# A change to a kernel

A Trainium2 kernel in raw Bass. Each change is traced through the code before it is run; then its result is given, and at the end why.

## The inputs

The reference program's inputs, by name, type and shape:

~~~text
x: float32 [64, 128, 256]
ctx_1024: float32 [64, 128, 256]
L0_xattn_Wq: float32 [256, 16]
L0_xattn_bq: float32 [16]
L0_xattn_Wout: float32 [256, 256]
L0_xattn_bout: float32 [256]
L0_ffn_w_gate: float32 [704, 256]
L0_ffn_w_up: float32 [704, 256]
L0_ffn_w_down: float32 [256, 704]
~~~

## The kernel

This version passes the check below. Parts that the changes do not touch are left out, as marked.

~~~python
from contextlib import ExitStack
import concourse.bass as bass
from concourse import mybir
ALU = mybir.AluOpType
ACT = mybir.ActivationFunctionType
AX = mybir.AxisListType
RMAX = bass.bass_isa.ReduceOp.max
F32 = mybir.dt.float32
F16 = mybir.dt.float16
BF16 = mybir.dt.bfloat16
U16 = mybir.dt.uint16
U32 = mybir.dt.uint32
P = 128
B, L, D = 64, 128, 256
DH = 16
HEADS = D // DH
FF = 704
K_TOP = 12
BLK = 16
NBX = D // BLK
NBH = FF // BLK
ROWS8 = L // HEADS
LN_EPS = 1e-5
KC = D // P
DCH = 2 * FF // P
LOCH = (FF + P - 1) // P
HALF = FF - (LOCH - 1) * P
UP = 1.0 + 2.0 ** -23
DOWN = 1.0 - 2.0 ** -23
SIXTH = UP / 6.0
TINY = 1e-12
# ... lines 32 to 34 left out
STICKY = 1.0 + 2.0 ** -9
GRID_SCALE, GRID_FLOOR = 512.0, 768.0
X_SCALE = 2.0 ** 11
W_TILES = 8
STEPS_A = B // W_TILES
UNITS = W_TILES // 2
GU_CH = 2 * FF // P
SEGS = [(256 * c, 256 * min(2, GU_CH - c)) for c in range(0, GU_CH, 2)] + [(256 * GU_CH + FF * j, FF) for j in range(2)]
WCOLS = 256 * GU_CH + 2 * FF
NP = B // 2
IH = BLK // 2
RUN_H, RUN_X = 2 * NBH, 2 * NBX
K_H, K_Q, K_S, K_W, K_R = 3, 5, 2, 7, 3
NS = 2 * (NBH + NBX)
SC0 = -2
FIRST, END = -6, NP + 3
N_PIECES = sum((n + RUN_H - 1) // P - n // P + 1 for n in range(0, 2 * FF, RUN_H))
def need(eng, sem, count):
    if not isinstance(count, int) or count > 0:
        eng.wait_ge(sem, count)
def high_half(ap):
    return ap.bitcast(U16).rearrange("p (n two) -> p n two", two=2)[:, :, 1]
def build(nc, x, ctx, wq, bq, wout, bout, w_gate, w_up, w_down, out):
    es = ExitStack()
    with es:
        def sb(name, shape, dt=F32):
            return es.enter_context(nc.sbuf_tensor(name, shape, dt))
        def sem(name):
            return es.enter_context(nc.semaphore(name))
        g_dram = nc.dram_tensor("g_scratch", [P, 2 * P], F32, kind="Internal").ap()
        w_dram = nc.dram_tensor("w_scratch", [P, 2 * P], F32, kind="Internal").ap()
        a_dram = nc.dram_tensor("a_scratch", [B * ROWS8, D], F32, kind="Internal").ap()
        xs = sb("xs", [P, B, D])
        ident = sb("ident", [P, P])
        ident16 = sb("ident16", [P, P], F16)
# ... lines 70 to 79 left out
        dT_hi = sb("dT_hi", [P, DCH, D], F16)
        dT_lo = sb("dT_lo", [P, LOCH, D], F16)
# ... lines 82 to 91 left out
        inv_out = sb("inv_out", [P, 1])
# ... lines 93 to 101 left out
        a_xT = sb("a_xT", [P, 2, 4, P])
# ... lines 103 to 126 left out
        h_sl, x_sl = sl[:, 0:RUN_H], sl[:, RUN_H:NS]
# ... lines 128 to 134 left out
        attn = w_raw[:, 2 * FF:2 * FF + 4 * D].rearrange("p (a n) -> p a n", a=2)
        xn = w_raw[:, 2 * FF + 4 * D:2 * FF + 6 * D]
        y_x = sb("y_x", [P, 2 * D])
        ctx16 = ctx_sb[:, :, :, :].rearrange("p a t d -> p (a t d)").bitcast(F16)
        hq = ctx16[:, 0:8 * FF].rearrange("p (a t n) -> p a t n", a=2, t=2)
        xq = ctx16[:, 8 * FF:8 * FF + 8 * D].rearrange("p (a t w n) -> p a t w n", a=2, t=2, w=2)
        e1 = sb("e1", [P, 8, P], F16)
        e2 = sb("e2", [P, 2, 7, P], F16)
        ps = es.enter_context(nc.psum_tensor("ps", [P, 8, 512], F32))
        def bank(k):
            return ps[:, k, :]
        def bank16(k):
            return ps[:, k, :].bitcast(F16).rearrange("p (c n) -> p c n", n=P)
        s = {n: sem(n) for n in (
            "w_loaded", "small_loaded", "in_loaded0", "in_loaded1", "attn_loaded0", "attn_loaded1",
            "stored", "consts", "w_steps", "w_pool", "w_lo", "w_hi", "w_tr", "w_ev",
            "stats", "pool_a", "xn_a", "trx", "trc", "evx", "evc", "proj", "qk_ev", "qk_tr", "qkT_ev", "v_kept",
            "g_done", "g_ev", "g_io", "t_steps", "t_pe", "t_exp", "t_io", "a_io",
            "x1_done", "st_steps", "pool_st", "xn_ready", "x_max", "x_sc", "sc_steps", "sl", "x_abs", "x_trunc", "x4_steps", "lox",
            "h_steps", "h_sc", "h_abs", "h_trunc", "h4_steps", "loh", "o_done",
            "tb1", "tb2", "ev1", "ev2", "gate_done", "gu_done", "sil_done", "d_done")}
        in_loaded = [s["in_loaded0"], s["in_loaded1"]]
        attn_loaded = [s["attn_loaded0"], s["attn_loaded1"]]
        def pairs(eng, step, lo, hi, n0, n1):
            for i in range(lo, 2 * n0):
                step(i, i % 2)
            with eng.Fori(n0, n1) as n:
                step(n * 2, 0)
                step(n * 2 + 1, 1)
            for i in range(2 * n1, hi):
                step(i, i % 2)
        def on(i, lo, hi):
            return not isinstance(i, int) or lo <= i < hi
        def gu_out(i):
            p = i % 2
            return ps[:, 3 * p:3 * p + 3, :].rearrange("p k n -> p (k n)")
        def chunks_of(w, g):
            o, n = SEGS[g]
            r = RUN_H if n == FF else RUN_X
            return w[:, o:o + n].rearrange("p (c ih r) -> p c ih r", ih=IH, r=r)
        def runs_of(w, g):
            o, n = SEGS[g]
            r = RUN_H if n == FF else RUN_X
            return w[:, FF * (g % 2):FF * (g % 2) + n].rearrange("p (ih c r) -> p c ih r", ih=IH, r=r)
        def pair_ok(n):
            return 0 <= n < NP
        def tile_ok(i):
            return 0 <= i < B
        def scaled(st):
            h, x = pair_ok(st - 1), pair_ok(st + 2)
            return (0 if h else RUN_H, NS if x else RUN_H) if h or x else None
        FILLS = []
# ... lines 187 to 194 left out
        EARLY = 5
# ... lines 196 to 211 left out
        SEG_AT = {(0, 0): 0, (0, 2): 1, (1, 0): 2, (1, 2): 3, (6, 0): 4, (6, 2): 5, (7, 0): 6, (7, 1): 7}
        LOOP_A = (1, STEPS_A // 2)
        LOOP_B = (3, 29)
        block = es.enter_context(nc.Block())
        @block.sync
        def _(sp):
            def load(i, p):
                if on(i, 2, STEPS_A):
                    sp.wait_ge(s["trc"], (i - 1) * UNITS)
                sp.dma_start(xs[:, bass.ds(i * W_TILES, W_TILES), :],
                             x[bass.ds(i * W_TILES, W_TILES)].rearrange("b l d -> l b d")).then_inc(in_loaded[p], 16)
                sp.dma_start(ctx_sb[:, p], ctx[bass.ds(i * W_TILES, W_TILES)].rearrange("b l d -> l b d")
                             ).then_inc(in_loaded[p], 16)
            load(0, 0)
            for m, w in enumerate((w_gate, w_up)):
                for ih in range(IH):
                    n0 = m * FF + ih * RUN_H
                    at = n0
                    while at < n0 + RUN_H:
                        c = at // P
                        n = min(P * (c + 1), n0 + RUN_H) - at
                        row = (at - n0) // 2 * BLK + 2 * ih
                        src = bass.AP(w.tensor, row * D, [[BLK * D, n // 2], [D, 2], [1, D]])
                        sp.dma_start(w_raw[at - P * c:at - P * c + n, D * c:D * (c + 1)], src).then_inc(s["w_loaded"], 16)
                        at += n
            down_v = w_raw[:, 256 * GU_CH:WCOLS].rearrange("p (c n) -> p c n", n=FF)
            sp.dma_start(down_v, w_down.rearrange("(c p) n -> p c n", p=P)).then_inc(s["w_loaded"], 16)
            sp.dma_start(wq_sb[:, :, :], wq.rearrange("(c p) n -> p c n", p=P)).then_inc(s["small_loaded"], 16)
            sp.dma_start(bq_bc[:, :], bq.rearrange("(a n) -> a n", a=1).broadcast_to([P, DH])
                         ).then_inc(s["small_loaded"], 16)
            sp.dma_start(bout_bc[:, :], bout.rearrange("(a n) -> a n", a=1).broadcast_to([P, D])
                         ).then_inc(s["small_loaded"], 16)
            sp.dma_start(wout_sb[:, :, :], wout.rearrange("(c p) n -> p c n", p=P)).then_inc(s["small_loaded"], 16)
            load(1, 1)
            with sp.Fori(*LOOP_A) as n:
                load(n * 2, 0)
                load(n * 2 + 1, 1)
            sp.wait_ge(s["g_ev"], 2)
            sp.dma_start(g_dram, g2[:, :, :].rearrange("p a n -> p (a n)")).then_inc(s["g_io"], 16)
            sp.wait_ge(s["g_io"], 16)
            sp.dma_start(dg[:, :], bass.AP(g_dram.tensor, 0, [[2 * P + 1, P], [1, P]])).then_inc(s["g_io"], 16)
            sp.wait_ge(s["t_steps"], 11)
            sp.dma_start(w_dram, w2[:, :, :].rearrange("p a n -> p (a n)")).then_inc(s["t_io"], 16)
            sp.wait_ge(s["t_io"], 16)
            sp.dma_start(cT[:, :], bass.AP(w_dram.tensor, P, [[2 * P - 1, P], [1, P]])).then_inc(s["t_io"], 16)
            sp.wait_ge(s["t_steps"], 16)
            sp.dma_start(a_dram.rearrange("(g p) n -> p g n", p=P), a_sb[:, :, :]).then_inc(s["a_io"], 16)
            sp.wait_ge(s["a_io"], 16)
            def load_attn(n):
                if n >= 2:
                    sp.wait_ge(s["x1_done"], n - 1)
                for t in range(2):
                    row = (2 * n + t) * ROWS8 * D
                    sp.dma_start(attn[:, n % 2, t * D:(t + 1) * D], bass.AP(a_dram.tensor, row, [[0, HEADS], [D, ROWS8], [1, D]])
                                 ).then_inc(attn_loaded[n % 2], 16)
            def store(i):
                sp.wait_ge(s["o_done"], i + 1)
                sp.dma_start(out[i], xs[:, i, :]).then_inc(s["stored"], 16)
            for st in range(FIRST, END):
                if pair_ok(st + 6):
                    load_attn(st + 6)
                for i in (2 * st - 5, 2 * st - 4):
                    if tile_ok(i):
                        store(i)
            sp.wait_ge(s["stored"], 16 * B)
        @block.gpsimd
        def _(pool):
            pool.memset(ident[:], 0.0).then_inc(s["consts"], 1)
            pool.memset(ones[:], 1.0).then_inc(s["consts"], 1)
            pool.memset(zeros[:], 0.0).then_inc(s["consts"], 1)
# ... lines 282 to 288 left out
            pool.wait_ge(s["consts"], 5)
            pool.tensor_copy(ident16[:], ident[:]).then_inc(s["consts"], 1)
            def w_lo(g):
                pool.wait_ge(s["w_hi"], g + 1)
                pool.tensor_tensor(chunks_of(w_q[1], g), runs_of(hb, g), chunks_of(w_q[0], g), ALU.subtract
                                   ).then_inc(s["w_lo"], 1)
            def rstd(mv, ve, r, nmr, width, done, base):
                pool.tensor_tensor(nmr, mv[..., 0], neg_one[:, 0:width], ALU.mult)
                pool.tensor_tensor(ve, mv[..., 1], eps_sb[:, 0:width], ALU.add).then_inc(done, 1)
                pool.wait_ge(done, base + 1)
                pool.tensor_tensor(r, ve, neg_half[:, 0:width], ALU.pow).then_inc(done, 1)
                pool.wait_ge(done, base + 2)
                pool.tensor_tensor(nmr, nmr, r, ALU.mult).then_inc(done, 1)
            def step_a(i, p):
                pool.wait_ge(s["stats"], 2 * (i + 1))
                if on(i, 2, STEPS_A):
                    pool.wait_ge(s["xn_a"], UNITS * (i - 1))
                rstd(a_mv[:, p], a_ve[:, p], a_r[:, p], a_nmr[:, p], W_TILES, s["pool_a"], 3 * i)
            def keep_v(i, p):
                pool.wait_ge(s["qk_ev"], i + 1)
                pool.tensor_copy(v_all[:, bass.ds(i, 1), :], qk[:, p, 1:2, :]).then_inc(s["v_kept"], 1)
# ... lines 310 to 331 left out
            for st in range(FIRST, END):
                j, xa, a, b = st - 1, st + 2, st + 5, st + 4
                if scaled(st):
                    n0, n1 = scaled(st)
                    need(pool, s["h_sc"], 2 * min(j + 1, NP))
                    need(pool, s["x_sc"], 2 * min(xa + 1, NP))
                    need(pool, s["loh"], j)
                    need(pool, s["lox"], min(xa, NP))
                    pool.tensor_tensor(sl[:, n0:n1], bm[:, 3, n0:n1],
                                       sh[:, 2 * n0:2 * n1].rearrange("p (b two) -> p b two", two=2)[:, :, 0],
                                       ALU.subtract).then_inc(s["sl"], 1)
                if pair_ok(j):
                    pool.wait_ge(s["h4_steps"], K_Q * (j + 1))
                    pool.wait_ge(s["sl"], st - SC0 + 1)
                    need(pool, s["tb2"], 2 * st + 1 if j >= 2 else 0)
                    for t in range(2):
                        last = pool.tensor_tensor(
                            hq[:, j % 2, t, FF:2 * FF].rearrange("p (ih b il) -> p ih b il", ih=IH, il=2),
                            h_c[:, :].bitcast(F16).rearrange("p (ih t b il) -> p t ih b il", ih=IH, t=2, il=2)[:, t],
                            h_sl[:, t * NBH:(t + 1) * NBH].unsqueeze(1).unsqueeze(3).broadcast_to([P, IH, NBH, 2]), ALU.mult)
                    last.then_inc(s["loh"], 1)
                if pair_ok(xa):
                    pool.wait_ge(s["x4_steps"], K_Q * (xa + 1))
                    pool.wait_ge(s["sl"], st - SC0 + 1)
                    need(pool, s["tb2"], 2 * st + 2 if xa >= 2 else 0)
                    for t in range(2):
                        last = pool.tensor_tensor(
                            xq[:, xa % 2, t, 1, :].rearrange("p (ih b il) -> p ih b il", ih=IH, il=2),
                            x_c[:, :].bitcast(F16).rearrange("p (ih t b il) -> p t ih b il", ih=IH, t=2, il=2)[:, t],
                            x_sl[:, t * NBX:(t + 1) * NBX].unsqueeze(1).unsqueeze(3).broadcast_to([P, IH, NBX, 2]), ALU.mult)
                    last.then_inc(s["lox"], 1)
                if pair_ok(a):
                    pool.wait_ge(attn_loaded[a % 2], 32 * (a // 2 + 1))
                    x1 = xs[:, 2 * a:2 * a + 2, :].rearrange("p t n -> p (t n)")
                    pool.tensor_tensor(x1, x1, attn[:, a % 2, :], ALU.add).then_inc(s["x1_done"], 1)
                if pair_ok(b):
                    pool.wait_ge(s["st_steps"], K_S * (b + 1))
# ... lines 369 to 371 left out
        def _(act):
            def w_hi(g):
                act.wait_ge(s["w_steps"], 7 + K_W * (g + 1))
                act.activation(chunks_of(w_q[0], g), runs_of(hb, g), ACT.Copy).then_inc(s["w_hi"], 1)
            def step_a(i, p):
                for u in range(UNITS):
# ... lines 378 to 390 left out
            def evac_x(m, p):
                act.wait_ge(s["trx"], m + 1)
                need(act, s["proj"], m - 1)
                act.activation(a_xT[:, p].rearrange("p c n -> p (c n)"), bank(p), ACT.Copy).then_inc(s["evx"], 1)
            pairs(act, step_a, 0, STEPS_A, LOOP_A[0], LOOP_A[1] - 1)
            evac_x(4 * STEPS_A - 1, 1)
            w_hi(len(SEGS) - 1)
            act.wait_ge(s["g_done"], STEPS_A)
            act.activation(g2[:, 0, :], bank(7)[:, 0:P], ACT.Copy).then_inc(s["g_ev"], 1)
            act.activation(g2[:, 1, :], bank(7)[:, 0:P], ACT.Copy).then_inc(s["g_ev"], 1)
            evacuate_weights(act, range(EARLY))
            act.wait_ge(s["t_steps"], 7)
# ... lines 403 to 405 left out
            def scales(n0, n1, factor, done):
                act.activation(bm[:, 3, n0:n1], bm[:, 1, n0:n1], ACT.Copy, scale=factor).then_inc(done, 1)
                act.activation(sh[:, 2 * n0:2 * n1].rearrange("p (b two) -> p b two", two=2),
                               bm[:, 1, n0:n1].unsqueeze(2).broadcast_to([P, n1 - n0, 2]), ACT.Copy, scale=factor
                               ).then_inc(done, 1)
            def split(t, c, y, abs_done, done):
                top = high_half(y[:, :]).bitcast(BF16)
                act.activation(c[:, :].bitcast(BF16), top, ACT.Abs, scale=GRID_SCALE).then_inc(abs_done, 1)
                act.activation(t[:, :].bitcast(F16), top, ACT.Copy, scale=STICKY).then_inc(done, 1)
            def ev1(i):
                act.wait_ge(s["tb1"], i - 3)
                act.activation(e1[:, :, :], bank16(6), ACT.Copy).then_inc(s["ev1"], 1)
            def ev2(i):
                c0, c1 = (0 if tile_ok(i - 4) else 3), (7 if tile_ok(i + 1) else 3)
                act.wait_ge(s["tb2"], i + 2)
                act.activation(e2[:, i % 2, c0:c1, :], bank16(6)[:, c0:c1, :], ACT.Copy).then_inc(s["ev2"], 1)
            def silu(i):
                act.wait_ge(s["gate_done"], i + 1)
                act.activation(sil[:, i % 2, :], gu_out(i)[:, 0:FF], ACT.Silu, scale=inv_gu[:, 0:1]).then_inc(s["sil_done"], 1)
            for st in range(FIRST, END):
                j, xa, xb = st - 1, st + 2, st + 3
                if tile_ok(2 * st - 4):
                    ev1(2 * st)
                if scaled(st):
                    act.wait_ge(s["sc_steps"], 2 * (st - SC0) + 1)
                    need(act, s["sl"], st - SC0)
                if pair_ok(j):
                    need(act, s["h4_steps"], K_Q * j)
                    scales(0, RUN_H, h_fac[:, 0:1], s["h_sc"])
                if pair_ok(xa):
                    need(act, s["x4_steps"], K_Q * xa)
                    scales(RUN_H, NS, X_SCALE * DOWN, s["x_sc"])
                    act.wait_ge(s["x4_steps"], K_Q * xa + 1)
                    need(act, s["lox"], xa)
                    split(x_t, x_c, y_x, s["x_abs"], s["x_trunc"])
                if tile_ok(2 * st - 4) or tile_ok(2 * st + 1):
                    ev2(2 * st)
                if pair_ok(j):
                    act.wait_ge(s["h4_steps"], K_Q * j + 1)
                    need(act, s["loh"], j)
                    split(h_t, h_c, y_h, s["h_abs"], s["h_trunc"])
                if tile_ok(2 * st):
                    silu(2 * st)
                if tile_ok(2 * st - 3):
                    ev1(2 * st + 1)
                if pair_ok(xb):
                    act.wait_ge(s["pool_st"], K_R * (xb + 1))
                    need(act, s["x4_steps"], K_Q * (xb - 1) + 1)
                    for t in range(2):
                        last = act.activation(xn[:, t * D:(t + 1) * D], xs[:, 2 * xb + t, :], ACT.Identity,
                                              scale=s_r[:, xb % 2, t:t + 1], bias=s_nmr[:, xb % 2, t:t + 1])
                    last.then_inc(s["xn_ready"], 1)
                if tile_ok(2 * st + 1):
                    silu(2 * st + 1)
                if tile_ok(2 * st - 3) or tile_ok(2 * st + 2):
                    ev2(2 * st + 1)
        @block.tensor
        def _(pe):
            pe.wait_ge(s["consts"], 6)
            pe.wait_ge(s["small_loaded"], 64)
            def project(m, p):
                u = p % UNITS
                for which, src, moved in ((0, a_xT, s["evx"]), (1, a_cT, s["evc"])):
                    pe.wait_ge(moved, m + 1)
                    for t in range(2):
                        col = which * P + (2 * u + t) * DH
                        for c in range(KC):
                            last = pe.matmul(bank(4 + p // UNITS)[:, col:col + DH], src[:, u % 2, 2 * t + c, :],
                                             wq_sb[:, c, :], start=(c == 0), stop=(c == KC - 1))
                last.then_inc(s["proj"], 1)
            def step_a(i, p):
                for u in range(UNITS):
# ... lines 478 to 485 left out
                    if u == 0:
                        pe.wait_ge(in_loaded[p], 32 * (i // 2 + 1) if isinstance(i, int) else 16 * (i - p) + 32)
                    need(pe, s["evc"], n - 1)
                    for t in range(2):
# ... lines 490 to 503 left out
            def transpose_qk(i, p):
                pe.wait_ge(s["qk_ev"], i + 1)
                for w in range(2):
                    last = pe.transpose(bank(6)[:, w * P:(w + 1) * P], qk[:, p, w, :], ident[:, :])
                last.then_inc(s["qk_tr"], 1)
            def add_g(i, first, final):
                pe.wait_ge(s["qkT_ev"], i + 1)
                pe.matmul(bank(7)[:, 0:P], qkT[:, 1, :], qkT[:, 0, :], start=first, stop=final).then_inc(s["g_done"], 1)
# ... lines 512 to 546 left out
            pe.wait_ge(s["qkT_ev"], STEPS_A)
            pe.matmul(bank(4)[:, 0:P], ones[:, :], dg[:, :], start=True, stop=True).then_inc(s["t_pe"], 1)
            for f in range(EARLY, len(FILLS)):
                transpose_weights(f)
# ... lines 551 to 559 left out
                    last = pe.matmul(bank(6 + g // 2)[:, (g % 2) * D:(g % 2 + 1) * D], v_rows[:, P * g:P * (g + 1), h],
                                     wp[:, h, :], start=(h == 0), stop=(h == 1))
                last.then_inc(s["t_pe"], 1)
            def gu_bank(i, k):
                n0, n1 = 512 * k, min(512 * (k + 1), 2 * FF)
                dst = gu_out(i)[:, n0:n1]
                xt = e2[:, (i + 1) % 2, 3:7, :]
                for c in range(KC):
                    pe.matmul(dst, xt[:, c, :], guT[0][:, c, n0:n1], start=(c == 0), stop=False)
                    pe.matmul(dst, xt[:, c, :], guT[1][:, c, n0:n1], start=False, stop=False)
                    last = pe.matmul(dst, xt[:, KC + c, :], guT[0][:, c, n0:n1], start=False, stop=(c == KC - 1))
                return last
            def down(i):
                j = i - 4
                dst = bank(7)[:, (j % 2) * D:(j % 2 + 1) * D]
                pe.wait_ge(s["ev1"], i - 3)
                need(pe, s["o_done"], j)
                for c in range(DCH):
                    if c == 8:
                        pe.wait_ge(s["ev2"], i + 2)
                    ht = e1[:, c, :] if c < 8 else e2[:, i % 2, c - 8, :]
                    last = pe.matmul(dst, ht, dT_hi[:, c, :], start=(c == 0), stop=(c == DCH - 1))
                    if c < LOCH:
                        pe.matmul(dst, ht, dT_lo[:, c, :], start=False, stop=False)
                last.then_inc(s["d_done"], 1)
            pe.wait_ge(s["t_steps"], 16)
            pe.wait_ge(s["w_ev"], len(FILLS))
            for i in range(-1, B + 4):
                st, t, j, a = i // 2, i % 2, i - 4, i + 1
                if tile_ok(j):
                    pe.wait_ge(s["loh"], j // 2 + 1)
                    pe.wait_ge(s["h4_steps"], K_Q * (j // 2 + 1))
                    need(pe, s["ev2"], i + 1)
                    for k in range(8):
                        last = pe.transpose(bank16(6)[:, k, :], hq[:, (j // 2) % 2, j % 2, k * P:(k + 1) * P], ident16[:, :])
                    last.then_inc(s["tb1"], 1)
                if tile_ok(i):
                    pe.wait_ge(s["ev2"], i + 1)
                    need(pe, s["h_steps"], K_H * ((i - 2) // 2) + 1 + i % 2 if i >= 2 else 0)
                    gu_bank(i, 0)
                    gu_bank(i, 1).then_inc(s["gate_done"], 1)
                if tile_ok(j):
                    pe.wait_ge(s["ev1"], i - 3)
                    for k in range(8, DCH):
                        last = pe.transpose(bank16(6)[:, k - 8, :], hq[:, (j // 2) % 2, j % 2, k * P:(k + 1) * P], ident16[:, :])
                else:
                    need(pe, s["ev2"], i + 1)
                if tile_ok(a):
                    pe.wait_ge(s["lox"], a // 2 + 1)
                    pe.wait_ge(s["x4_steps"], K_Q * (a // 2 + 1))
                    for k in range(4):
                        last = pe.transpose(bank16(6)[:, 3 + k, :],
                                            xq[:, (a // 2) % 2, a % 2, k // 2, (k % 2) * P:(k % 2 + 1) * P], ident16[:, :])
                if tile_ok(j) or tile_ok(a):
                    last.then_inc(s["tb2"], 1)
                if tile_ok(i):
                    gu_bank(i, 2).then_inc(s["gu_done"], 1)
                if tile_ok(j):
                    down(i)
        @block.vector
        def _(dve):
            ws, n_gu = s["w_steps"], 256 * GU_CH // BLK
            def anchor(c):
                return dve.tensor_scalar(c.bitcast(BF16), c.bitcast(BF16), GRID_FLOOR, None, ALU.max)
            def offset(c, t):
                return dve.tensor_tensor(t.bitcast(F16), c.bitcast(BF16), t.bitcast(F16), ALU.subtract)
            def grid(c, t):
                return dve.tensor_tensor(c.bitcast(F16), c.bitcast(BF16), t.bitcast(F16), ALU.subtract)
            def w_segment(g):
# ... lines 629 to 634 left out
                dve.tensor_tensor(y.rearrange(runs, ih=IH, il=2),
                                  w_raw[:, o:o + n].rearrange("p (b ih il) -> p ih b il", ih=IH, il=2),
                                  w_rs[:, b0:b0 + nb].unsqueeze(1).unsqueeze(3).broadcast_to(shape), ALU.mult).then_inc(ws, 1)
                if g == 0:
                    dve.wait_ge(ws, at + 1)
# ... lines 640 to 654 left out
                dve.tensor_tensor(hb[:, FF * (g % 2):FF * (g % 2) + n].rearrange(runs, ih=IH, il=2),
                                  t.bitcast(BF16).rearrange(runs, ih=IH, il=2),
                                  w_s[:, b0:b0 + nb].unsqueeze(1).unsqueeze(3).broadcast_to(shape), ALU.mult).then_inc(ws, 1)
            def stats_a(i, p, t0, t1):
                if t0 == 0:
                    dve.wait_ge(in_loaded[p], 32 * (i // 2 + 1) if isinstance(i, int) else 16 * (i - p) + 32)
                    need(dve, s["pool_a"], 3 * (i - 1))
                    dve.nop(nofuse=True)
# ... lines 663 to 671 left out
            def evac_qk(i, p):
                dve.wait_ge(s["proj"], UNITS * (i + 1))
                need(dve, s["v_kept"], i - 1)
                need(dve, s["qk_tr"], i - 1)
                dve.tensor_tensor(qk[:, p].rearrange("p w (t d) -> p (w t) d", d=DH),
                                  bank(4 + p)[:, 0:2 * P].rearrange("p (t d) -> p t d", d=DH),
                                  bq_bc[:, :].unsqueeze(1).broadcast_to([P, 2 * W_TILES, DH]), ALU.add
                                  ).then_inc(s["qk_ev"], 1)
            def evac_qkT(i):
                dve.wait_ge(s["qk_tr"], i + 1)
                need(dve, s["g_done"], i)
                dve.tensor_copy(qkT[:, :, :].rearrange("p w n -> p (w n)"), bank(6)[:, 0:2 * P]).then_inc(s["qkT_ev"], 1)
# ... lines 684 to 723 left out
            dve.tensor_scalar(h_fac[:, 0:1], h_tmp[:, 0:1], DOWN, None, ALU.mult)
            dve.tensor_scalar(inv_out[:, :], w_inv[:, 1:2], h_tmp[:, 1:2], None, ALU.mult).then_inc(ws, 1)
            ts = s["t_steps"]
            big = 3.0e38
            dve.wait_ge(s["t_pe"], 1)
            dve.tensor_scalar(corr[:, 0, 0:P], bank(4)[:, 0:P], 1.0 / (B * DH), None, ALU.mult).then_inc(ts, 1)
            dve.memset(corr[:, 1, P:P + 4], big)
            dve.wait_ge(ts, 1)
# ... lines 732 to 739 left out
            dve.tensor_scalar(wexp[:, 1, :], corr[:, 2, 0:P], -big, None, ALU.is_equal).then_inc(ts, 1)
            dve.tensor_scalar(nmx[:, :], top[:, 0, 0:1], -1.0, None, ALU.mult).then_inc(ts, 1)
            dve.wait_ge(s["t_exp"], 1)
            dve.wait_ge(ts, 7)
            dve.tensor_tensor(wexp[:, 2, :], wexp[:, 0, :], wexp[:, 1, :], ALU.mult).then_inc(ts, 1)
            dve.wait_ge(ts, 8)
            dve.tensor_reduce(tsum[:, 0:1], wexp[:, 2, :], AX.X, ALU.add).then_inc(ts, 1)
# ... lines 747 to 749 left out
            dve.tensor_scalar(w2[:, 0, :], wexp[:, 2, :], tsum[:, 1:2], None, ALU.mult)
            dve.tensor_scalar(w2[:, 1, :], wexp[:, 2, :], tsum[:, 1:2], None, ALU.mult).then_inc(ts, 1)
            dve.wait_ge(s["t_pe"], 2)
            dve.tensor_copy(wp[:, :, :].rearrange("p h n -> p (h n)"), bank(5)).then_inc(ts, 1)
            for g in range(4):
                dve.wait_ge(s["t_pe"], 3 + g + (1 if g % 2 == 0 else 0))
                dve.tensor_tensor(a_sb[:, g, :], bank(6 + g // 2)[:, (g % 2) * D:(g % 2 + 1) * D], bout_bc[:, :],
                                  ALU.add).then_inc(ts, 1)
            hs, sc, h4, x4, stp = s["h_steps"], s["sc_steps"], s["h4_steps"], s["x4_steps"], s["st_steps"]
            runs = "p (ih b il) -> p ih b il"
            def gate_up(i):
                dve.wait_ge(s["sil_done"], i + 1)
                dve.wait_ge(s["gu_done"], i + 1)
                h_v = hb[:, :].rearrange("p (ih t r) -> p t ih r", ih=IH, t=2)[:, i % 2]
                split = "p (ih r) -> p ih r"
                dve.scalar_tensor_tensor(out=h_v, in0=gu_out(i)[:, FF:2 * FF].rearrange(split, ih=IH), scalar=inv_gu[:, 0:1],
                                         in1=sil[:, i % 2, :].rearrange(split, ih=IH), op0=ALU.mult, op1=ALU.mult
                                         ).then_inc(hs, 1)
            def residual(i):
                dve.wait_ge(s["d_done"], i + 1)
                dve.scalar_tensor_tensor(out=xs[:, i, :], in0=bank(7)[:, (i % 2) * D:(i % 2 + 1) * D], scalar=inv_out[:, 0:1],
                                         in1=xs[:, i, :], op0=ALU.mult, op1=ALU.add).then_inc(s["o_done"], 1)
            for st in range(FIRST, END):
                j, xa, b = st - 1, st + 2, st + 4
                has_h, has_x, has_st = pair_ok(j), pair_ok(xa), pair_ok(b)
                if has_h:
                    gate_up(2 * j + 1)
                if tile_ok(2 * st - 5):
                    residual(2 * st - 5)
                if has_h:
                    dve.wait_ge(hs, K_H * j + 2)
                    dve.tensor_reduce(bm[:, 0, 0:RUN_H], hb[:, :].rearrange("p (ih b il) -> p b ih il", ih=IH, il=2), AX.XY,
                                      ALU.max, apply_absolute_value=True).then_inc(hs, 1)
                if has_x:
                    dve.wait_ge(s["xn_ready"], xa + 1)
                    dve.tensor_reduce(bm[:, 0, RUN_H:NS], xn.rearrange("p (b i) -> p b i", i=BLK), AX.X, ALU.max,
                                      apply_absolute_value=True).then_inc(s["x_max"], 1)
                if scaled(st):
# ... lines 788 to 791 left out
                    need(dve, s["x_sc"], 2 * min(xa, NP))
                    dve.tensor_scalar(bm[:, 1, n0:n1], bm[:, 0, n0:n1], SIXTH, TINY, ALU.mult, ALU.max).then_inc(sc, 1)
                    dve.wait_ge(sc, 2 * (st - SC0) + 1)
                    dve.reciprocal(bm[:, 2, n0:n1], bm[:, 1, n0:n1]).then_inc(sc, 1)
# ... lines 796 to 807 left out
                if has_x:
                    dve.wait_ge(s["x_abs"], xa + 1)
                    anchor(x_c[:, :]).then_inc(x4, 1)
                    dve.wait_ge(s["x_trunc"], xa + 1)
                    dve.wait_ge(x4, K_Q * xa + 2)
                    offset(x_c[:, :], x_t[:, :]).then_inc(x4, 1)
                    dve.wait_ge(x4, K_Q * xa + 3)
                    grid(x_c[:, :], x_t[:, :]).then_inc(x4, 1)
                    dve.wait_ge(x4, K_Q * xa + 4)
                    dve.wait_ge(s["x_sc"], 2 * (xa + 1))
                    need(dve, s["tb2"], 2 * st + 2 if xa >= 2 else 0)
                    dve.tensor_tensor(xq[:, xa % 2, :, 0, :].rearrange("p t (ih r) -> p ih t r", ih=IH),
                                      x_c[:, :].bitcast(F16).rearrange("p (ih t r) -> p ih t r", ih=IH, t=2),
                                      x_sh.rearrange("p (t r) -> p t r", t=2).unsqueeze(1).broadcast_to([P, IH, 2, RUN_X]),
                                      ALU.mult).then_inc(x4, 1)
                if has_st:
                    dve.wait_ge(s["x1_done"], b + 1)
                    dve.nop(nofuse=True)
                    for t in range(2):
                        last = dve.bn_stats(s_bst[:, b % 2, t, :], xs[:, 2 * b + t, :])
                    last.then_inc(stp, 1)
                if has_h:
                    dve.wait_ge(s["h_abs"], j + 1)
                    anchor(h_c[:, :]).then_inc(h4, 1)
                if tile_ok(2 * st - 4):
                    residual(2 * st - 4)
                if has_h:
                    dve.wait_ge(s["h_trunc"], j + 1)
                    dve.wait_ge(h4, K_Q * j + 2)
                    offset(h_c[:, :], h_t[:, :]).then_inc(h4, 1)
                    dve.wait_ge(h4, K_Q * j + 3)
                    grid(h_c[:, :], h_t[:, :]).then_inc(h4, 1)
                    dve.wait_ge(h4, K_Q * j + 4)
                    dve.wait_ge(s["h_sc"], 2 * (j + 1))
                    need(dve, s["tb2"], 2 * st + 1 if j >= 2 else 0)
                    dve.tensor_tensor(hq[:, j % 2, :, 0:FF].rearrange("p t (ih r) -> p ih t r", ih=IH),
                                      h_c[:, :].bitcast(F16).rearrange("p (ih t r) -> p ih t r", ih=IH, t=2),
                                      h_sh.rearrange("p (t r) -> p t r", t=2).unsqueeze(1).broadcast_to([P, IH, 2, RUN_H]),
                                      ALU.mult).then_inc(h4, 1)
                if tile_ok(2 * st):
                    gate_up(2 * st)
# ... lines 849 to 855 left out
_INS = ['x', 'ctx_1024', 'L0_xattn_Wq', 'L0_xattn_bq', 'L0_xattn_Wout', 'L0_xattn_bout', 'L0_ffn_w_gate',
        'L0_ffn_w_up', 'L0_ffn_w_down']
def kernel(**inputs):
# ... lines 859 to 864 left out
    for name in _INS:
        a = _np.ascontiguousarray(inputs[name])
        arrays[f"in_{name}_dram"] = a
        args.append(nc.dram_tensor(f"in_{name}_dram", a.shape, _mybir.dt.from_np(a.dtype), kind="ExternalInput").ap())
    args.append(nc.dram_tensor("out_0_dram", (B, L, D), _mybir.dt.float32, kind="ExternalOutput").ap())
# ... lines 870 to 873 left out
~~~

## The check

Each version is built for the chip and then run in the instruction-level simulator with its race detector on. The run must end, and the outputs must be finite and agree with the reference within bounds. A version can fail by a data race, a semaphore race, a deadlock, NaN or inf, wrong values, a read of memory that it has not written, or a refusal by the build. The simulator fills memory that was never written with NaN and refuses most reads of bytes that still belong to an earlier tile.

## Change 1, to the kernel above

~~~diff
--- before.py
+++ after.py
@@ -47,7 +47,8 @@
 K_H, K_Q, K_S, K_W, K_R = 3, 5, 2, 7, 3
 NS = 2 * (NBH + NBX)
 SC0 = -2
-FIRST, END = -6, NP + 3
+FIRST, END = -6, NP + 4
+LAG = 6
 N_PIECES = sum((n + RUN_H - 1) // P - n // P + 1 for n in range(0, 2 * FF, RUN_H))
 def need(eng, sem, count):
     if not isinstance(count, int) or count > 0:
@@ -138,8 +139,8 @@
         ctx16 = ctx_sb[:, :, :, :].rearrange("p a t d -> p (a t d)").bitcast(F16)
         hq = ctx16[:, 0:8 * FF].rearrange("p (a t n) -> p a t n", a=2, t=2)
         xq = ctx16[:, 8 * FF:8 * FF + 8 * D].rearrange("p (a t w n) -> p a t w n", a=2, t=2, w=2)
-        e1 = sb("e1", [P, 8, P], F16)
-        e2 = sb("e2", [P, 2, 7, P], F16)
+        hqT = sb("hqT", [P, 4, DCH, P], F16)
+        xqT = a_xT[:, :, :, :].rearrange("p a c n -> p (a c n)").bitcast(F16).rearrange("p (a c n) -> p a c n", a=2, n=P)
         ps = es.enter_context(nc.psum_tensor("ps", [P, 8, 512], F32))
         def bank(k):
             return ps[:, k, :]
@@ -152,7 +153,7 @@
             "g_done", "g_ev", "g_io", "t_steps", "t_pe", "t_exp", "t_io", "a_io",
             "x1_done", "st_steps", "pool_st", "xn_ready", "x_max", "x_sc", "sc_steps", "sl", "x_abs", "x_trunc", "x4_steps", "lox",
             "h_steps", "h_sc", "h_abs", "h_trunc", "h4_steps", "loh", "o_done",
-            "tb1", "tb2", "ev1", "ev2", "gate_done", "gu_done", "sil_done", "d_done")}
+            "hT", "xT", "gate_done", "gu_done", "sil_done", "d_done")}
         in_loaded = [s["in_loaded0"], s["in_loaded1"]]
         attn_loaded = [s["attn_loaded0"], s["attn_loaded1"]]
         def pairs(eng, step, lo, hi, n0, n1):
@@ -258,21 +259,38 @@
             sp.dma_start(a_dram.rearrange("(g p) n -> p g n", p=P), a_sb[:, :, :]).then_inc(s["a_io"], 16)
             sp.wait_ge(s["a_io"], 16)
             def load_attn(n):
-                if n >= 2:
-                    sp.wait_ge(s["x1_done"], n - 1)
+                need(sp, s["x1_done"], n - 1)
                 for t in range(2):
                     row = (2 * n + t) * ROWS8 * D
                     sp.dma_start(attn[:, n % 2, t * D:(t + 1) * D], bass.AP(a_dram.tensor, row, [[0, HEADS], [D, ROWS8], [1, D]])
                                  ).then_inc(attn_loaded[n % 2], 16)
+            def turn_h(i):
+                sp.wait_ge(s["loh"], i + 1)
+                sp.wait_ge(s["h4_steps"], K_Q * (i // 2 + 1))
+                need(sp, s["d_done"], i - 3)
+                sp.dma_start_transpose(hqT[:, i % 4, :, :], hq[:, (i // 2) % 2, i % 2, :]).then_inc(s["hT"], 16)
+            def turn_x(n):
+                sp.wait_ge(s["lox"], n + 1)
+                sp.wait_ge(s["x4_steps"], K_Q * (n + 1))
+                need(sp, s["gu_done"], 2 * (n - 1))
+                sp.dma_start_transpose(xqT[:, n % 2, :, :], xq[:, n % 2].rearrange("p t w n -> p (t w n)")).then_inc(s["xT"], 16)
             def store(i):
                 sp.wait_ge(s["o_done"], i + 1)
                 sp.dma_start(out[i], xs[:, i, :]).then_inc(s["stored"], 16)
+            load_attn(0)
+            load_attn(1)
             for st in range(FIRST, END):
-                if pair_ok(st + 6):
+                if tile_ok(2 * st - LAG - 1):
+                    store(2 * st - LAG - 1)
+                if pair_ok(st - 2):
+                    turn_h(2 * st - 4)
+                    turn_h(2 * st - 3)
+                if pair_ok(st + 1):
+                    turn_x(st + 1)
+                if pair_ok(st + 6) and st + 6 >= 2:
                     load_attn(st + 6)
-                for i in (2 * st - 5, 2 * st - 4):
-                    if tile_ok(i):
-                        store(i)
+                if tile_ok(2 * st - LAG):
+                    store(2 * st - LAG)
             sp.wait_ge(s["stored"], 16 * B)
         @block.gpsimd
         def _(pool):
@@ -335,7 +353,7 @@
                     n0, n1 = scaled(st)
                     need(pool, s["h_sc"], 2 * min(j + 1, NP))
                     need(pool, s["x_sc"], 2 * min(xa + 1, NP))
-                    need(pool, s["loh"], j)
+                    need(pool, s["loh"], 2 * j)
                     need(pool, s["lox"], min(xa, NP))
                     pool.tensor_tensor(sl[:, n0:n1], bm[:, 3, n0:n1],
                                        sh[:, 2 * n0:2 * n1].rearrange("p (b two) -> p b two", two=2)[:, :, 0],
@@ -343,17 +361,17 @@
                 if pair_ok(j):
                     pool.wait_ge(s["h4_steps"], K_Q * (j + 1))
                     pool.wait_ge(s["sl"], st - SC0 + 1)
-                    need(pool, s["tb2"], 2 * st + 1 if j >= 2 else 0)
+                    need(pool, s["hT"], 32 * (j - 1))
                     for t in range(2):
-                        last = pool.tensor_tensor(
+                        pool.tensor_tensor(
                             hq[:, j % 2, t, FF:2 * FF].rearrange("p (ih b il) -> p ih b il", ih=IH, il=2),
                             h_c[:, :].bitcast(F16).rearrange("p (ih t b il) -> p t ih b il", ih=IH, t=2, il=2)[:, t],
-                            h_sl[:, t * NBH:(t + 1) * NBH].unsqueeze(1).unsqueeze(3).broadcast_to([P, IH, NBH, 2]), ALU.mult)
-                    last.then_inc(s["loh"], 1)
+                            h_sl[:, t * NBH:(t + 1) * NBH].unsqueeze(1).unsqueeze(3).broadcast_to([P, IH, NBH, 2]), ALU.mult
+                            ).then_inc(s["loh"], 1)
                 if pair_ok(xa):
                     pool.wait_ge(s["x4_steps"], K_Q * (xa + 1))
                     pool.wait_ge(s["sl"], st - SC0 + 1)
-                    need(pool, s["tb2"], 2 * st + 2 if xa >= 2 else 0)
+                    need(pool, s["xT"], 16 * (xa - 1))
                     for t in range(2):
                         last = pool.tensor_tensor(
                             xq[:, xa % 2, t, 1, :].rearrange("p (ih b il) -> p ih b il", ih=IH, il=2),
@@ -412,20 +430,11 @@
                 top = high_half(y[:, :]).bitcast(BF16)
                 act.activation(c[:, :].bitcast(BF16), top, ACT.Abs, scale=GRID_SCALE).then_inc(abs_done, 1)
                 act.activation(t[:, :].bitcast(F16), top, ACT.Copy, scale=STICKY).then_inc(done, 1)
-            def ev1(i):
-                act.wait_ge(s["tb1"], i - 3)
-                act.activation(e1[:, :, :], bank16(6), ACT.Copy).then_inc(s["ev1"], 1)
-            def ev2(i):
-                c0, c1 = (0 if tile_ok(i - 4) else 3), (7 if tile_ok(i + 1) else 3)
-                act.wait_ge(s["tb2"], i + 2)
-                act.activation(e2[:, i % 2, c0:c1, :], bank16(6)[:, c0:c1, :], ACT.Copy).then_inc(s["ev2"], 1)
             def silu(i):
                 act.wait_ge(s["gate_done"], i + 1)
                 act.activation(sil[:, i % 2, :], gu_out(i)[:, 0:FF], ACT.Silu, scale=inv_gu[:, 0:1]).then_inc(s["sil_done"], 1)
             for st in range(FIRST, END):
                 j, xa, xb = st - 1, st + 2, st + 3
-                if tile_ok(2 * st - 4):
-                    ev1(2 * st)
                 if scaled(st):
                     act.wait_ge(s["sc_steps"], 2 * (st - SC0) + 1)
                     need(act, s["sl"], st - SC0)
@@ -438,16 +447,12 @@
                     act.wait_ge(s["x4_steps"], K_Q * xa + 1)
                     need(act, s["lox"], xa)
                     split(x_t, x_c, y_x, s["x_abs"], s["x_trunc"])
-                if tile_ok(2 * st - 4) or tile_ok(2 * st + 1):
-                    ev2(2 * st)
                 if pair_ok(j):
                     act.wait_ge(s["h4_steps"], K_Q * j + 1)
-                    need(act, s["loh"], j)
+                    need(act, s["loh"], 2 * j)
                     split(h_t, h_c, y_h, s["h_abs"], s["h_trunc"])
                 if tile_ok(2 * st):
                     silu(2 * st)
-                if tile_ok(2 * st - 3):
-                    ev1(2 * st + 1)
                 if pair_ok(xb):
                     act.wait_ge(s["pool_st"], K_R * (xb + 1))
                     need(act, s["x4_steps"], K_Q * (xb - 1) + 1)
@@ -457,8 +462,6 @@
                     last.then_inc(s["xn_ready"], 1)
                 if tile_ok(2 * st + 1):
                     silu(2 * st + 1)
-                if tile_ok(2 * st - 3) or tile_ok(2 * st + 2):
-                    ev2(2 * st + 1)
         @block.tensor
         def _(pe):
             pe.wait_ge(s["consts"], 6)
@@ -563,59 +566,32 @@
             def gu_bank(i, k):
                 n0, n1 = 512 * k, min(512 * (k + 1), 2 * FF)
                 dst = gu_out(i)[:, n0:n1]
-                xt = e2[:, (i + 1) % 2, 3:7, :]
+                xt = xqT[:, (i // 2) % 2, 4 * (i % 2):4 * (i % 2) + 4, :]
                 for c in range(KC):
                     pe.matmul(dst, xt[:, c, :], guT[0][:, c, n0:n1], start=(c == 0), stop=False)
                     pe.matmul(dst, xt[:, c, :], guT[1][:, c, n0:n1], start=False, stop=False)
                     last = pe.matmul(dst, xt[:, KC + c, :], guT[0][:, c, n0:n1], start=False, stop=(c == KC - 1))
                 return last
-            def down(i):
-                j = i - 4
-                dst = bank(7)[:, (j % 2) * D:(j % 2 + 1) * D]
-                pe.wait_ge(s["ev1"], i - 3)
-                need(pe, s["o_done"], j)
+            def down(j):
+                dst = bank(6 + j % 2)[:, 0:D]
+                pe.wait_ge(s["hT"], 16 * (j + 1))
+                need(pe, s["o_done"], j - 1)
                 for c in range(DCH):
-                    if c == 8:
-                        pe.wait_ge(s["ev2"], i + 2)
-                    ht = e1[:, c, :] if c < 8 else e2[:, i % 2, c - 8, :]
-                    last = pe.matmul(dst, ht, dT_hi[:, c, :], start=(c == 0), stop=(c == DCH - 1))
+                    last = pe.matmul(dst, hqT[:, j % 4, c, :], dT_hi[:, c, :], start=(c == 0), stop=(c == DCH - 1))
                     if c < LOCH:
-                        pe.matmul(dst, ht, dT_lo[:, c, :], start=False, stop=False)
+                        pe.matmul(dst, hqT[:, j % 4, c, :], dT_lo[:, c, :], start=False, stop=False)
                 last.then_inc(s["d_done"], 1)
             pe.wait_ge(s["t_steps"], 16)
             pe.wait_ge(s["w_ev"], len(FILLS))
-            for i in range(-1, B + 4):
-                st, t, j, a = i // 2, i % 2, i - 4, i + 1
-                if tile_ok(j):
-                    pe.wait_ge(s["loh"], j // 2 + 1)
-                    pe.wait_ge(s["h4_steps"], K_Q * (j // 2 + 1))
-                    need(pe, s["ev2"], i + 1)
-                    for k in range(8):
-                        last = pe.transpose(bank16(6)[:, k, :], hq[:, (j // 2) % 2, j % 2, k * P:(k + 1) * P], ident16[:, :])
-                    last.then_inc(s["tb1"], 1)
+            for i in range(B + LAG):
                 if tile_ok(i):
-                    pe.wait_ge(s["ev2"], i + 1)
+                    pe.wait_ge(s["xT"], 16 * (i // 2 + 1))
                     need(pe, s["h_steps"], K_H * ((i - 2) // 2) + 1 + i % 2 if i >= 2 else 0)
                     gu_bank(i, 0)
                     gu_bank(i, 1).then_inc(s["gate_done"], 1)
-                if tile_ok(j):
-                    pe.wait_ge(s["ev1"], i - 3)
-                    for k in range(8, DCH):
-                        last = pe.transpose(bank16(6)[:, k - 8, :], hq[:, (j // 2) % 2, j % 2, k * P:(k + 1) * P], ident16[:, :])
-                else:
-                    need(pe, s["ev2"], i + 1)
-                if tile_ok(a):
-                    pe.wait_ge(s["lox"], a // 2 + 1)
-                    pe.wait_ge(s["x4_steps"], K_Q * (a // 2 + 1))
-                    for k in range(4):
-                        last = pe.transpose(bank16(6)[:, 3 + k, :],
-                                            xq[:, (a // 2) % 2, a % 2, k // 2, (k % 2) * P:(k % 2 + 1) * P], ident16[:, :])
-                if tile_ok(j) or tile_ok(a):
-                    last.then_inc(s["tb2"], 1)
-                if tile_ok(i):
                     gu_bank(i, 2).then_inc(s["gu_done"], 1)
-                if tile_ok(j):
-                    down(i)
+                if tile_ok(i - LAG):
+                    down(i - LAG)
         @block.vector
         def _(dve):
             ws, n_gu = s["w_steps"], 256 * GU_CH // BLK
@@ -767,15 +743,15 @@
                                          ).then_inc(hs, 1)
             def residual(i):
                 dve.wait_ge(s["d_done"], i + 1)
-                dve.scalar_tensor_tensor(out=xs[:, i, :], in0=bank(7)[:, (i % 2) * D:(i % 2 + 1) * D], scalar=inv_out[:, 0:1],
+                dve.scalar_tensor_tensor(out=xs[:, i, :], in0=bank(6 + i % 2)[:, 0:D], scalar=inv_out[:, 0:1],
                                          in1=xs[:, i, :], op0=ALU.mult, op1=ALU.add).then_inc(s["o_done"], 1)
             for st in range(FIRST, END):
                 j, xa, b = st - 1, st + 2, st + 4
                 has_h, has_x, has_st = pair_ok(j), pair_ok(xa), pair_ok(b)
                 if has_h:
                     gate_up(2 * j + 1)
-                if tile_ok(2 * st - 5):
-                    residual(2 * st - 5)
+                if tile_ok(2 * st - LAG - 1):
+                    residual(2 * st - LAG - 1)
                 if has_h:
                     dve.wait_ge(hs, K_H * j + 2)
                     dve.tensor_reduce(bm[:, 0, 0:RUN_H], hb[:, :].rearrange("p (ih b il) -> p b ih il", ih=IH, il=2), AX.XY,
@@ -815,7 +791,7 @@
                     grid(x_c[:, :], x_t[:, :]).then_inc(x4, 1)
                     dve.wait_ge(x4, K_Q * xa + 4)
                     dve.wait_ge(s["x_sc"], 2 * (xa + 1))
-                    need(dve, s["tb2"], 2 * st + 2 if xa >= 2 else 0)
+                    need(dve, s["xT"], 16 * (xa - 1))
                     dve.tensor_tensor(xq[:, xa % 2, :, 0, :].rearrange("p t (ih r) -> p ih t r", ih=IH),
                                       x_c[:, :].bitcast(F16).rearrange("p (ih t r) -> p ih t r", ih=IH, t=2),
                                       x_sh.rearrange("p (t r) -> p t r", t=2).unsqueeze(1).broadcast_to([P, IH, 2, RUN_X]),
@@ -829,8 +805,8 @@
                 if has_h:
                     dve.wait_ge(s["h_abs"], j + 1)
                     anchor(h_c[:, :]).then_inc(h4, 1)
-                if tile_ok(2 * st - 4):
-                    residual(2 * st - 4)
+                if tile_ok(2 * st - LAG):
+                    residual(2 * st - LAG)
                 if has_h:
                     dve.wait_ge(s["h_trunc"], j + 1)
                     dve.wait_ge(h4, K_Q * j + 2)
@@ -839,7 +815,7 @@
                     grid(h_c[:, :], h_t[:, :]).then_inc(h4, 1)
                     dve.wait_ge(h4, K_Q * j + 4)
                     dve.wait_ge(s["h_sc"], 2 * (j + 1))
-                    need(dve, s["tb2"], 2 * st + 1 if j >= 2 else 0)
+                    need(dve, s["hT"], 32 * (j - 1))
                     dve.tensor_tensor(hq[:, j % 2, :, 0:FF].rearrange("p t (ih r) -> p ih t r", ih=IH),
                                       h_c[:, :].bitcast(F16).rearrange("p (ih t r) -> p ih t r", ih=IH, t=2),
                                       h_sh.rearrange("p (t r) -> p t r", t=2).unsqueeze(1).broadcast_to([P, IH, 2, RUN_H]),
~~~

### Trace

1. The diff, in order.
 - Constants: `END` goes from NP+3 to NP+4 = 36, and `LAG = 6` is new.
 - Buffers: `e1` and `e2` go. `hqT` [P,4,11,128] F16 is new. `xqT` is an F16 view of `a_xT`.
 - Semaphores: `tb1`, `tb2`, `ev1`, `ev2` go. `hT`, `xT` come.
 - SP: `load_attn` moves, `turn_h` and `turn_x` issue DMA transposes, and stores lag by 6 and 7.
 - Pool: `loh` counts tiles instead of pairs, and `hq`/`xq` reuse waits on `hT`/`xT`.
 - ACT: `ev1`/`ev2` are removed, and the `loh` count is doubled.
 - PE: transposes are removed, `gu_bank` reads `xqT`, and `down` reads `hqT` and writes bank 6 or 7.
 - DVE: residuals use bank 6+i%2 with the new lag, and `xq`/`hq` reuse waits on `xT`/`hT`.

2. Shapes and space. `a_xT` holds 2·4·128·4 = 4096 B, or 2048 F16 elements, which is exactly a=2, c=8, n=128. `hqT` takes 4·11·128·2 = 11264 B. `e1` and `e2` gave back 2048 + 3584 = 5632 B, so growth is 5632 B. Many allocations are left out, so the total cannot be formed. `hq` and `xq` end at 8·704 + 8·256 = 7680 of the 8192 F16 elements in `ctx16`.

3. Are the transposes legal? They issue from SP, which is HWDGE, with a 2-byte dtype, 128 partitions and an SBUF destination. The Trainium skill's DMA page allows exactly this. `hq[:, (i // 2) % 2, i % 2, :]` is [128,1408], giving 11 blocks of 128; `xq[:, n % 2]` is [128,1024], giving 8. Offsets are multiples of 2816 B and 2048 B, and destination slots are 2816 B and 2048 B, so the relative offsets keep 32-byte alignment. All transposes come from one stream, SP, so the corruption rule between streams is not met. How the builder takes a 3-D output is not shown.

4. Does `xqT` carry the layout `gu_bank` wants? A row of `xq` is t, w, n: t=0 high 256, t=0 low 256, then t=1. Transposed block c therefore is 4t + 2w + half. `xt` is `4 * (i % 2)` onward; `xt[:, c]` is high and `xt[:, KC + c]` is low. That agrees. For `hqT`, a row is 704 high then 704 low, the same order that the removed 11 PE transposes had.

5. `a_xT` old readers. `turn_x(0)` waits `lox` >= 1, which follows x1 of pair 0, the load of `a_dram`, and `t_steps` >= 16, all after the projections. The overlay is ordered.

6. Slot reuse on the write side. `turn_h(i)` needs `d_done` >= i-3, so `down(i-4)` has read slot i%4. `turn_x(n)` needs `gu_done` >= 2(n-1), so pair n-2 is read through tile 2n-3. Both close.

7. PSUM. `down(j)` needs `o_done` >= j-1, so residual j-2 has left the same bank. Residual j-1 may read the other bank at the same time. Gate/up stays in banks 0 to 5. Earlier uses of 6 and 7 are behind `t_steps` >= 16. No bank conflict.

8. Does anything deadlock? Middle step st=10:
 - DVE: `gate_up(19)`, `residual(13)`, x of pair 12 waiting `xT` >= 176, `residual(14)`, h of pair 9 waiting `hT` >= 256, `gate_up(20)`.
 - `residual(13)` needs `down(13)` at PE i=19. That needs `h_steps` for tile 17, done at DVE st=9, and `hT` >= 224, from `turn_h(13)` at SP st=8.
 - `xT` >= 176 needs `turn_x(10)` at SP st=9, which needs `gu_done` >= 18, already passed.
 - `residual(14)` needs PE i=20, `xT` for pair 10 and `gate_up(18)` from DVE st=9. Present.
 - `hT` >= 256 needs turns through tile 15, at SP st=9. Their `d_done` >= 12 comes from `down(11)` at PE i=17.
 No cycle appears.

9. Ends. `load_attn(0)` and `(1)` precede the loop; `load_attn(2)` is at st=-4 and needs `x1_done` >= 1, from pool st=-5. The last is `residual(63)` at st=35, from `down(63)` at PE i=69, the last trip of `range(70)`. `store(63)` is at st=35. `turn_h(63)` is at st=33. All present.

10. `loh` in new units: `turn_h(i)` waits i+1, while Pool and ACT wait 2j. Tile i's increment is the (i+1)th. The high part waits `K_Q * (i // 2 + 1)`. These agree. The removed PE and ACT waits on `ev1`, `ev2`, `tb1` and `tb2` guarded `e1`, `e2` and bank 6, which no longer carry those values.

11. Can an `hT` wait be met by the wrong DMA? SP issues `turn_h(2 * st - 4)` and then `turn_h(2 * st - 3)`, each `.then_inc(s["hT"], 16)`. Between them stand `loh`, `h4_steps` and `need(sp, s["d_done"], i - 3)`. For tile 17 these are `loh` >= 18, `h4_steps` >= 45 and `d_done` >= 14; none says that `turn_h(16)` has landed. Both are in flight on one semaphore.

12. Readers of it: `down(16)` waits `hT` >= 272. With 256 from tiles 0 to 15 complete, the next 16 counts may be, say, 10 from tile 16 and 6 from tile 17. The DMA page of the Trainium skill says engines finish independently and that two DMAs in flight on one semaphore let such a wait pass early; it asks for one semaphore per in-flight slot. `down(16)` could then read part of slot 0 before it is written. Issue on one queue does not give completion order.

13. Could another wait force it? `down(16)` has only `hT` and `o_done` >= 15, the latter about `residual(14)`. Nothing separates tile 16's increments from tile 17's. The reuse waits are alike: Pool for pair 9 waits `hT` >= 256 while tiles 16 and 17, pair 8, may already be issued.

14. `xT` likewise. `turn_x(6)` needs `lox` >= 7, and Pool's pair 6 waits `xT` >= 80, so pair 4 landed but pair 5 may not have. `gu_done` >= 10 speaks of tile 9, pair 4. So `turn_x(5)` and `turn_x(6)` can overlap, and PE's wait `xT` >= 96 for tile 10 can be met by a mixture. The loads elsewhere avoid this: `attn_loaded` has one semaphore per slot and each wait takes both DMAs (32), and `in_loaded` is also split by parity.

15. Weighing. Layout, slots, banks and step order close. The open fault is the shared completion counts, first reached when the first pair of `turn_h` is in flight, or earlier with `turn_x(0)`/`turn_x(1)`. It is expected that the race detector reports a wait that increments of different DMAs can meet. The doubt is whether it treats transposes of one queue as finishing in order, and whether the builder takes the 3-D transpose output.

Verdict before the run: it fails with a semaphore race (chance of passing: 30 in 100).

### Result

The version failed with a semaphore race.

~~~text
SemaphoreRace: SP (I-166) increments semaphore 154:xT from 16 to 32 and is not ordered after PE (I-3335)'s wait for it >= 16, which can be met by SP (I-160) (incremented it to 16) and also by this update: on hardware the wait may pass after either.
~~~

## Trying a fix

Steps 11 to 15 found it. SP I-160 is `turn_x(0)`, I-166 is `turn_x(1)`, and PE I-3335 is the `xT` >= 16 wait. Each transpose must start after the previous one's full count; SP waits supply that for `xT` and `hT`.

~~~diff
--- before.py
+++ after.py
@@ -269,4 +269,5 @@
                 sp.wait_ge(s["h4_steps"], K_Q * (i // 2 + 1))
                 need(sp, s["d_done"], i - 3)
+                need(sp, s["hT"], 16 * i)
                 sp.dma_start_transpose(hqT[:, i % 4, :, :], hq[:, (i // 2) % 2, i % 2, :]).then_inc(s["hT"], 16)
             def turn_x(n):
@@ -274,4 +275,5 @@
                 sp.wait_ge(s["x4_steps"], K_Q * (n + 1))
                 need(sp, s["gu_done"], 2 * (n - 1))
+                need(sp, s["xT"], 16 * n)
                 sp.dma_start_transpose(xqT[:, n % 2, :, :], xq[:, n % 2].rearrange("p t w n -> p (t w n)")).then_inc(s["xT"], 16)
             def store(i):
~~~

Increment n+1 of each semaphore now follows all increments that any wait for 16n counts, so PE, Pool and DVE waits are covered. The new SP waits need only transposes already issued, so they add no cycle, and no space or semaphore is used. A hidden fault remains possible in the values of the 3-D transpose output or in left-out readers of `a_xT`; a pass is still the likelier outcome. Chance of passing: 77 in 100.

The patched version passed the check.

The run confirms that the two SP waits clear the race and that the 3-D transposes give right values; the patched version was not run on a chip. The patch cures the fault with more order than needed. The try's "must start after the previous one's full count" is too strong: an increment that is ordered after the wait itself is safe as well, which one semaphore per slot would give, since the slot's next transpose waits for its reader's `gu_done` or `d_done`. With the patch, transposes on `xT` no longer overlap each other, nor those on `hT`, and SP's later loads and stores queue behind the waits. The `hT` hunk was never tested alone, and the message named only `xT`.

## Why change 1 failed

The message states the deciding rule, and the DMA page of the Trainium skill explains it: two DMAs in flight on one semaphore can fill a count together before either has landed. Before the change PE made the transposes itself and incremented `tb1` and `tb2` in its own program order, so no count mixed two DMAs. A chip could be harmed: the gate/up matmuls could read `xqT` before all of it is written (not run).

The trace in hindsight. The forecast was right. Steps 11 and 12 found the mechanism on `hT`; step 14 carried it to `xT`, and step 15 named `turn_x(0)`/`turn_x(1)`, the reported pair.

Step 14 is right that `turn_x(5)` and `turn_x(6)` can overlap: `turn_x(6)` waits `gu_done` >= 2·5 = 10, so gate/up of tiles 0 to 9 is done, but tile 10's wait `xT` >= 96 need not have passed. Its "so pair 4 landed" is too strong as drawn from the count of 80, since increments of `turn_x(5)` could help to meet that wait.

The result settles the first doubt of step 15: transposes of one queue are not taken as finishing in order. The failing version already showed that the 3-D transpose output builds, since it reached the race detector; the patched version shows that its values are right. Step 2 could not form the space total because of left-out lines, and the pass shows that the buffers fit. The `hT` sharing is the same kind of fault, and the patched version orders it too.

To carry over. When several DMAs increment one semaphore, as after PE transposes become DMA transposes, check for each wait on it that the next DMA to increment it is issued only after that wait has passed, or after the increments that the wait counts have all arrived; otherwise give each slot its own semaphore and recount the waits.
